# A change to a kernel

A Trainium2 kernel in raw Bass. Each change is traced through the code before it is run; then its result is given, and at the end why.

## The inputs

The reference program's inputs, by name, type and shape:

~~~text
x: float32 [3125, 256]
src: int32 [100000]
dst: int32 [100000]
edge_type_8: int32 [100000]
edge_weight: float32 [100000]
node_vec: float32 [3125]
L0_gnn_W1: float32 [256, 128]
L0_gnn_b1: float32 [128]
L0_gnn_W2: float32 [128, 64]
L0_gnn_b2: float32 [64]
L0_gnn_W3: float32 [64, 128]
L0_gnn_b3: float32 [128]
L0_gnn_W4: float32 [128, 256]
L0_gnn_b4: float32 [256]
L1_gnn_gat_w: float32 [256, 256]
L1_gnn_gat_a_src: float32 [4, 64]
L1_gnn_gat_a_tgt: float32 [4, 64]
L1_gnn_gat_b: float32 [256]
L1_gnn_ln_local_g: float32 [256]
L1_gnn_ln_local_b: float32 [256]
L1_gnn_ln_global_g: float32 [256]
L1_gnn_ln_global_b: float32 [256]
L1_gnn_ln2_g: float32 [256]
L1_gnn_ln2_b: float32 [256]
L1_gnn_in_proj_w: float32 [512, 256]
L1_gnn_conv_w: float32 [256, 4]
L1_gnn_conv_b: float32 [256]
L1_gnn_x_proj_w: float32 [48, 256]
L1_gnn_dt_proj_w: float32 [256, 16]
L1_gnn_dt_proj_b: float32 [256]
L1_gnn_A_log: float32 [256, 16]
L1_gnn_D_param: float32 [256]
L1_gnn_out_proj_w: float32 [256, 256]
L1_gnn_wl: float32 [256, 256]
L1_gnn_wg: float32 [256, 256]
L1_gnn_ff1_w: float32 [512, 256]
L1_gnn_ff1_b: float32 [512]
L1_gnn_ff2_w: float32 [256, 512]
L1_gnn_ff2_b: float32 [256]
L2_gnn_weights: float32 [3, 8, 256, 256]
L2_gnn_roots: float32 [3, 256, 256]
L2_gnn_biases: float32 [3, 256]
L3_gnn_W: float32 [256, 128]
L3_gnn_attn_l: float32 [2, 64]
L3_gnn_attn_r: float32 [2, 64]
L3_gnn_gat_bias: float32 [128]
L3_gnn_lin_W: float32 [128, 256]
L3_gnn_lin_b: float32 [256]
~~~

## The kernel

This version passes the check below. Parts that the changes do not touch are left out, as marked.

~~~python
from contextlib import ExitStack
import concourse.bass as bass
from concourse import mybir
F32, BF16, F16, I32 = mybir.dt.float32, mybir.dt.bfloat16, mybir.dt.float16, mybir.dt.int32
ALU, ACT, AX = mybir.AluOpType, mybir.ActivationFunctionType, mybir.AxisListType
P = 128
N = 3125
D = 256
T = -(-N // P)
NP = T * P
E = 100000
C = -(-E // P)
CT = -(-C // P)
# ... lines 14 to 18 left out
BANKS = [(b, min(b + BANK, NP)) for b in range(0, NP, BANK)]
NEG = -2.0 ** 100
EPS = 1e-5
J = 400
NJ = NP // J
GD = 16
NG = NP // GD
PER = P // GD
W16 = T * GD
RING = 2
Q = 4
WIDE = 4 * J
SLOTS = 7
AHEAD = 3
# ... lines 33 to 38 stand in the diff
class Tick:
    def __init__(self, sem, eng=None):
        self.sem, self.eng, self.n, self.i, self.per, self.base = sem, eng, 0, None, 0, 0
    def loop(self, i, per):
        self.base, self.n, self.i, self.per = self.n, 0, i, per
    def end(self, turns):
        assert self.n == self.per, (self.n, self.per)
        self.n, self.i = self.base + turns * self.per, None
    def value(self):
        return self.n if self.i is None else self.i * self.per + (self.base + self.n)
# ... lines 49 to 60 left out
    def sb(self, name, shape, dt=F32):
        return self.ctx.enter_context(self.nc.sbuf_tensor(f"{self.name}_{name}", shape, dt))
# ... lines 63 to 66 left out
    def sems(self, *names):
        return [self.sem(n) for n in names]
# ... lines 69 to 72 left out
def constants(nc, g):
    with Phase(nc, "const") as ph:
        s_fill, s_sel = ph.sems("fill", "sel")
        num = ph.sb("num", [P, NP], I32)
        off = ph.sb("off", [P, NG], I32)
        base = ph.sb("base", [P, T], I32)
        lanes = ph.sb("lanes", [P, P, Q], I32)
        s_iota, s_cast = ph.sems("iota", "cast")
        block = ph.block()
        @block.gpsimd
        def _(pool):
            nc.gpsimd.memset(g.ident[:, :], 1.0).then_inc(s_fill, 1)
            nc.gpsimd.memset(g.ones[:, :], 1.0)
            nc.gpsimd.memset(g.ones16[:, :], 1.0)
            nc.gpsimd.memset(g.zeros[:, :], 0.0)
            pool.wait_ge(s_fill, 1)
            nc.gpsimd.affine_select(out=g.ident[:, :], in_=g.ident[:, :], compare_op=ALU.is_equal, fill=0.0,
                                    base=0, pattern=[[-1, P]], channel_multiplier=1).then_inc(s_sel, 1)
# ... lines 91 to 97 stand in the diff
        def _(dve):
            dve.wait_ge(s_iota, 4)
# ... lines 100 to 106 stand in the diff
    R = CT - 1
    H = NG // 2
    W = CT * P
    with Phase(nc, "edge") as ph:
        raw = ph.sb("raw", [P, 3, CT, P], I32)
        val = ph.sb("val", [P, 3, CT, P])
        node = ph.sb("node", [P, CT, P])
        ints = ph.sb("ints", [P, 2, W], I32)
        bits = ph.sb("bits", [P, 4, W], I32)
        ends = ph.sb("ends", [P, 2 * CT])
        endsT = ph.sb("endsT", [2 * CT, P])
        row = ph.sb("row", [H, 2, W])
        cnum = ph.sb("cnum", [H, C])
        cnumi = ph.sb("cnumi", [H, C], I32)
        hit = ph.sb("hit", [H, C])
        low = ph.sb("low", [H, C])
# ... lines 123 to 133 left out
        s_fill, s_in, s_val, s_end, s_T, s_Tc, s_st, s_row, s_v, s_io, s_sp, s_fl = ph.sems(
# ... lines 135 to 137 left out
        def _(pool):
            nc.gpsimd.memset(raw[:, :, R, :], PAD).then_inc(s_fill, 1)
            nc.gpsimd.iota(cnumi[:, :], [[1, C]], base=0, channel_multiplier=0).then_inc(s_io, 1)
            nc.gpsimd.iota(edge0i[:, 0:2, :], [[GD * H, 2], [GD, 2]], base=0, channel_multiplier=GD).then_inc(s_io, 1)
            nc.gpsimd.iota(edge0i[:, 2, :], [[2, 2]], base=0, channel_multiplier=2).then_inc(s_io, 1)
        @block.sync
        def _(sp):
# ... lines 145 to 158 left out
            with nc.allow_non_contiguous_dma(reason="400 numbers"):
                for k in range(2):
                    sp.dma_start(dram_span[k, 0:NG].rearrange("(h q) -> q h", q=H), span[:, 0:2, k]).then_inc(s_st, 16)
                    sp.dma_start(dram_span[k, NG:].rearrange("(q o) -> q o", o=1), span[0:NPAIR, 2, k:k + 1]).then_inc(s_st, 16)
# ... lines 163 to 180 left out
        def _(dve):
# ... lines 182 to 184 left out
            nc.vector.tensor_reduce(ends[:, 0:CT], val[:, 1], AX.X, ALU.min)
            nc.vector.tensor_reduce(ends[:, CT:], val[:, 1], AX.X, ALU.max).then_inc(s_end, 1)
            v(nc.vector.tensor_scalar(node[:, R, :], val[:, 2, R, :], float(REL - 1), None, ALU.min))
            v(nc.vector.tensor_copy(val[:, 2, R, :], node[:, R, :]))
            row_number(nc, node[:, :, :], val[:, 0], val[:, 2]).then_inc(s_val, 1)
            dve.wait_ge(s_T, 1)
            nc.vector.tensor_copy(endsT[:, :], pend[:, :]).then_inc(s_Tc, 1)
            dve.wait_ge(s_T, 3)
            nc.vector.tensor_copy(ints[:, 0, :], psum[0][:, 0:W])
            v(nc.vector.tensor_copy(ints[:, 1, :], psum[1][:, 0:W]))
            nc.vector.tensor_scalar(g.dsts[:, :], psum[1][:, 0:W], -float(HALF), None, ALU.add)
# ... lines 196 to 206 stand in the diff
            dve.wait_ge(s_row, 16)
            for h in range(3):
                v(nc.vector.tensor_scalar(tmp[:, :], row[:, 0, 0:C], edge0[:, h, 1:2], None, ALU.is_lt))
                v(nc.vector.scalar_tensor_tensor(hit[:, :], row[:, 1, 0:C], edge0[:, h, 0:1], tmp[:, :], ALU.is_ge, ALU.mult))
                nc.vector.scalar_tensor_tensor(low[:, :], hit[:, :], -1e6, cnum[:, :], ALU.mult, ALU.add)
                v(nc.vector.scalar_tensor_tensor(tmp[:, :], cnum[:, :], 1.0, hit[:, :], ALU.add, ALU.mult))
# ... lines 213 to 216 left out
            first, count, total, ones, upto = (work[:, k, :] for k in range(5))
            low_t, last_t, first_t, some_t, whole_t = (tiles[:, k, :] for k in range(5))
            steps_t, shared_t = g.tile_steps[:, :], g.tile_shared[:, :]
            of_tile = lambda k: flat[:, k, 0:NG].rearrange("o (t q) -> o t q", q=PER)
# ... lines 221 to 246 left out
            for a, b in ((0, NG), (NG, NG + NPAIR)):
                v(nc.vector.tensor_tensor_scan(total[:, a:b], ones[:, a:b], count[:, a:b], 0.0, ALU.mult, ALU.add))
            nc.vector.tensor_copy(g.groups[:, :, 0], first)
            nc.vector.tensor_copy(g.groups[:, :, 1], count)
            nc.vector.tensor_tensor(g.groups[:, :, 2], total, count, ALU.subtract)
def whole(v, nc, x, size):
# ... lines 253 to 255 left out
    v(nc.vector.tensor_scalar(x, x, 2.0 ** 23, None, ALU.subtract))
def first_target_tile(nc, g, later):
    W = CT * P
    NB = NPAIR // PER
    with Phase(nc, "own0") as ph:
        low = ph.sb("low", [P, RING, P, Q], F16)
        high = ph.sb("high", [P, RING, Q // 2, W16, 2], F16)
        numi = ph.sb("numi", [P, W16, 2], I32)
# ... lines 264 to 283 stand in the diff
            nc.vector.tensor_scalar(ints[:, 0, :], g.rows[:, :], REL - 1, None, ALU.bitwise_and)
# ... lines 285 to 310 stand in the diff
                nc.vector.tensor_tensor(slot_of(high, slot).rearrange("p a k n q -> p (a k) n q"),
                                        num1[:, :, :].unsqueeze(1).to_broadcast([P, Q // 2, W16, 2]),
                                        slot_of(mine, slot).rearrange("p a (k q) -> p (a k) q", q=2).unsqueeze(2)
                                        .to_broadcast([P, Q // 2, W16, 2]), ALU.is_equal).then_inc(s_hot, 1)
# ... lines 315 to 321 stand in the diff
            v(nc.vector.tensor_scalar(moved[:, 0:1], steps_t[:, 0:1], 2.0, few[0:1, 0:1], ALU.subtract, ALU.mult))
            v(nc.vector.tensor_tensor(first_t[:, 0:1], first_t[:, 0:1], moved[:, 0:1], ALU.add))
            v(nc.vector.tensor_tensor(steps_t[:, 0:1], steps_t[:, 0:1], moved[:, 0:1], ALU.subtract))
            v(nc.vector.tensor_reduce(turns[:, :], steps_t, AX.X, ALU.add))
            v(nc.vector.tensor_copy(rounds[:, :], turns[:, :]))
            whole(v, nc, rounds[:, :], SLOTS)
            nc.vector.tensor_copy(g.turns[:, :], rounds[:, :])
            v(nc.vector.scalar_tensor_tensor(turns[:, :], rounds[:, :], float(SLOTS), turns[:, :], ALU.mult, ALU.subtract))
# ... lines 330 to 334 left out
            nc.vector.tensor_tensor(g.spans[:, :, 2], total_t, steps_t, ALU.subtract)
            nc.vector.tensor_scalar(g.spans[:, 1:T, 4], steps_t[:, 1:T], float(AHEAD), None, ALU.subtract)
# ... lines 337 to 340 left out
        def _(pe):
            nc.tensor.matmul(flag[:, :], g.ones[0:1, :], g.few[0:1, 0:1], start=True, stop=True).then_inc(s_flag, 1)
            pe.sem_inc(s_used, RING)
            pe.sem_inc(s_copied, 4)
            regs = tile_registers(pe, "pair")
            def group(n, k, first, count, before):
                bank = acc[k % 4]
                pe.wait_ge(s_copied, n + 1)
                nc.tensor.matmul(bank[:, 0:W16], g.zeros[:, 0:P], g.zeros[:, 0:W16], start=True, stop=False)
                with pe.Fori(0, count, 1) as j:
                    slot = pe.snap((before + j) % RING)
                    pe.wait_ge(s_hot, before + j + 1)
# ... lines 353 to 356 left out
                    last.then_inc(s_used, 1)
                nc.tensor.matmul(bank[:, 0:1], g.zeros[:, 0:P], g.zeros[:, 0:1], start=False, stop=True).then_inc(s_sum, 1)
# ... lines 359 to 362 left out
        def _(act):
            act.wait_ge(s_few, 1)
            for n in range(NPAIR):
                act.wait_ge(s_sum, n + 1)
                nc.scalar.activation(counts[:, :, n * GD:(n + 1) * GD], acc[n % 4][:, 0:W16].rearrange("p (h c) -> p h c", c=GD),
                                     ACT.Relu, scale=few[:, 0:1]).then_inc(s_copied, 1)
            act.wait_ge(s_copied, NPAIR + 4)
def in_register(register):
    return bass.RuntimeValue.of_register_unchecked(register)
def span_of(nc, eng, regs, early=1):
# ... lines 373 to 375 left out
    first, count, again = (eng.snap(loaded[k]) for k in (0, 1, 3))
    before, late = (eng.snap(r) for r in counted)
    return (nc.s_assert_within(first, 0, NOWHERE, skip_runtime_bounds_check_because=why),
            nc.s_assert_within(count, early + 1, most, skip_runtime_bounds_check_because=why),
            nc.s_assert_within(before, 0, T * most, skip_runtime_bounds_check_because=why),
            nc.s_assert_within(again, 0, NOWHERE, skip_runtime_bounds_check_because=why),
            nc.s_assert_within(late, 1, most, skip_runtime_bounds_check_because=why))
def step_start(nc, chunk):
    return nc.s_assert_within(chunk, 0, CT * P - G_SUM, skip_runtime_bounds_check_because="spans end near C")
def adjacency(nc, g):
    with Phase(nc, "adj") as ph:
        low = ph.sb("low", [P, RING, P, Q], F16)
        high = ph.sb("high", [P, RING, Q // 2, W16, 2], F16)
        numi = ph.sb("numi", [P, W16, 2], I32)
        num1 = ph.sb("num1", [P, W16, 2], F16)
        mine = ph.sb("mine", [P, RING, Q], F16)
# ... lines 392 to 400 left out
        s_io, s_num, s_mine, s_hot, s_used, s_sum, s_copied, s_strip, s_tp, s_miss, s_post, s_v, s_m, s_mt = ph.sems(
            "io", "num", "mine", "hot", "used", "sum", "copied", "strip", "tp", "miss", "post", "v", "m", "mt")
# ... lines 403 to 407 left out
        block = ph.block()
        def tiles(eng, step):
            step(0, 0, 0)
            with eng.Fori(0, T // 2, 1) as i:
                step(2 * i + 1, 1, i)
                step(2 * i + 2, 0, i + 1)
        @block.vector
# ... lines 415 to 431 stand in the diff
                nc.vector.tensor_tensor(slot_of(high, slot).rearrange("p a k n q -> p (a k) n q"),
                                        num1[:, :, :].unsqueeze(1).to_broadcast([P, Q // 2, W16, 2]),
                                        slot_of(mine, slot).rearrange("p a (k q) -> p (a k) q", q=2).unsqueeze(2)
                                        .to_broadcast([P, Q // 2, W16, 2]), ALU.is_equal).then_inc(s_hot, 1)
# ... lines 436 to 442 stand in the diff
            nc.vector.tensor_reduce(g.outdeg[:, :], deg[:, 0:W16].rearrange("p (t d) -> p t d", d=GD), AX.X, ALU.add).then_inc(s_v, 1)
            dve.wait_ge(s_v, 3)
            nc.vector.tensor_reduce(most[:, :], g.outdeg[:, :], AX.X, ALU.max).then_inc(s_m, 1)
            dve.wait_ge(s_mt, 2)
            nc.vector.tensor_reduce(most[0:1, :], acc[0][0:1, 0:P], AX.X, ALU.max).then_inc(s_v, 1)
            dve.wait_ge(s_v, 4)
            nc.vector.tensor_scalar(most[0:1, :], most[0:1, :], 256.0, 1.0, ALU.is_ge, ALU.add).then_inc(s_v, 1)
            dve.wait_ge(s_v, 5)
            nc.vector.tensor_scalar(g.strips_before[:, :], g.numbers[0:1, 0:32], float(HALF), most[0:1, 0:1], ALU.add, ALU.mult)
            nc.vector.tensor_scalar(g.few[:, :], most[0:1, 0:1], -1.0, 2.0, ALU.mult, ALU.add)
            nc.vector.tensor_scalar(g.low_tiles[:, :], most[0:1, 0:1], float(T - 1), float(T - 2), ALU.mult, ALU.subtract)
# ... lines 454 to 459 stand in the diff
            regs = tile_registers(pe, "group")
            pe.sem_inc(s_copied, 4)
            pe.sem_inc(s_miss, 2)
            nc.tensor.matmul(deg[:, 0:W16], g.zeros[:, 0:P], g.zeros[:, 0:W16], start=True, stop=False)
            def group(n, k, first, count, before):
                bank = acc[k % 4]
                pe.wait_ge(s_copied, n + 1)
                nc.tensor.matmul(bank[:, 0:W16], g.zeros[:, 0:P], g.zeros[:, 0:W16], start=True, stop=False)
                with pe.Fori(0, count, 1) as j:
                    slot = pe.snap((before + j) % RING)
                    pe.wait_ge(s_hot, before + j + 1)
                    for i in range(Q):
                        last = nc.tensor.matmul(bank[:, 0:W16], low[:, bass.ds(slot, 1), :, i].rearrange("p a n -> p (a n)"),
                                                high[:, bass.ds(slot, 1), i // 2, :, i % 2].rearrange("p a n -> p (a n)"),
                                                start=False, stop=False)
                    last.then_inc(s_used, 1)
                nc.tensor.matmul(bank[:, 0:1], g.zeros[:, 0:P], g.zeros[:, 0:1], start=False, stop=True).then_inc(s_sum, 1)
# ... lines 477 to 507 left out
        def _(act):
# ... lines 509 to 516 left out
            def step(t, u, i):
                after = not isinstance(t, int)
                for k in range(PER):
                    if k == 0:
                        act.wait_ge(s_adjst[u], i * 16)
                    act.wait_ge(s_sum, t * PER + (k + 1))
                    nc.scalar.copy(counts[u][:, :, k * GD:(k + 1) * GD],
                                   acc[k % 4][:, 0:W16].rearrange("p (t d) -> p t d", d=GD)).then_inc(s_copied, 1)
                    if after and 1 <= k <= NBK:
                        missing(t - 1, 1 - u, k - 1, i if u else i - 1)
                act.wait_ge(s_copied, t * PER + (PER + 4))
# ... lines 528 to 538 left out
        def _(sp):
            columns = lambda a: a.rearrange("p s d -> p (s d)")
            def stored(t, u):
                a = t * P if isinstance(t, int) else sp.snap(t * P)
                need = t + 1 if isinstance(t, int) else sp.snap(t + 1)
                copied = t * PER + (PER + 4) if isinstance(t, int) else sp.snap(t * PER + (PER + 4))
                sp.wait_ge(s_copied, copied)
# ... lines 546 to 683 left out
def aggregate(nc, name, g, F, y, out, beside=None, y_dram=None):
    U = 5
    W = 3 * F
    with Phase(nc, name) as ph:
# ... lines 688 to 694 left out
        s_y, s_split, s_sum, s_out, s_v = ph.sems("y", "split", "sum", "out", "v")
# ... lines 696 to 701 left out
        def _(sp):
            if y_dram is not None:
                sp.dma_start(y[:, :, :], nodes(y_dram)).then_inc(s_y, 16)
            with sp.Fori(0, T // U, 1) as i:
                count, before = strips_of(sp, i)
# ... lines 707 to 713 left out
        def _(pe):
# ... lines 715 to 718 left out
            with pe.Fori(0, T // U, 1) as i:
                count, before = strips_of(pe, i)
                for u in range(U):
# ... lines 722 to 730 left out
                    nc.tensor.matmul(acc[u][:, 0:W], g.zeros[:, 0:P], g.zeros[:, 0:W], start=False, stop=True).then_inc(s_sum, 1)
        @block.scalar
        def _(act):
            with act.Fori(0, T // U, 1) as i:
                for u in range(U):
                    act.wait_ge(s_sum, i * U + (u + 1))
                    nc.scalar.copy(sums[:, bass.ds(i * U + u, 1), :].rearrange("p t w -> p (t w)"),
                                   acc[u][:, 0:W]).then_inc(s_out, 1)
        @block.vector
        def _(dve):
# ... lines 741 to 746 left out
            nc.vector.tensor_tensor(part(2), rest[:, :, :], part(1), ALU.subtract).then_inc(s_split, 1)
# ... lines 748 to 793 left out
    def act(self, nc, act, x, before=None):
# ... lines 795 to 810 left out
def load_x(nc, g, x, x_dram, later):
    with Phase(nc, "loadx") as ph:
# ... lines 813 to 818 left out
        s_z, s_in, s_st, s_v, s_d = ph.sems("z", "in", "st", "v", "d")
        s_ld, s_low, s_ind, s_sum, s_lst, s_h = ph.sems("ld", "low", "ind", "sum", "lst", "h")
# ... lines 821 to 823 left out
        def _(dve):
            nc.vector.memset(buf[:, whole, :], 0.0).then_inc(s_z, 1)
            trips = dve.value_load(g.low_tiles[0:1, 0:1], min_val=1, max_val=T)
            with dve.Fori(0, trips, 1) as i:
# ... lines 828 to 830 left out
                nc.vector.tensor_tensor(low[:, :, :], counts[:, :, :], high[:, :, :], ALU.subtract).then_inc(s_low, 1)
# ... lines 832 to 836 left out
                nc.vector.tensor_tensor(g.indeg[:, bass.ds(i, 1)], g.indeg[:, bass.ds(i, 1)], ind[:, 0:1], ALU.add).then_inc(s_sum, 1)
            dve.wait_ge(s_sum, trips)
# ... lines 839 to 842 left out
        def _(pe):
            trips = pe.value_load(g.low_tiles[0:1, 0:1], min_val=1, max_val=T)
            with pe.Fori(0, trips, 1) as i:
                pe.wait_ge(s_low, i + 1)
                pe.wait_ge(s_sum, i)
# ... lines 848 to 851 left out
        def _(act):
            trips = act.value_load(g.low_tiles[0:1, 0:1], min_val=1, max_val=T)
            with act.Fori(0, trips, 1) as i:
                a = act.snap(i * P)
                below = act.snap(i * P + NP)
                act.wait_ge(s_sum, i)
# ... lines 858 to 874 left out
def gcn_stack(nc, g, x_dram, ranking, W1, b1, W2, b2, W3, b3, W4, b4, x_out):
    F = 64
    with Phase(nc, "gcn") as top:
# ... lines 878 to 925 left out
        with Phase(nc, "gcns") as st:
# ... lines 927 to 963 left out
            with Phase(nc, "gcno") as ph:
# ... lines 965 to 1007 left out
                def _(dve):
# ... lines 1009 to 1012 left out
                    def before(_, a, b):
                        mine = [k for k, pr in enumerate(pairs) if a <= pr[0] < b]
                        for k in mine:
                            pr = pairs[k]
                            dve.wait_ge(s_m, k + 1)
                            nc.vector.tensor_tensor(w[:, pr[0]:pr[-1] + 1, :],
                                                    mm[k % 2][:, 0:len(pr) * D].rearrange("p (t d) -> p t d", d=D),
                                                    b4r[:, :].unsqueeze(1).to_broadcast([P, len(pr), D]), ALU.add).then_inc(s_r, 1)
                        dve.wait_ge(s_r, mine[-1] + 1)
                        v(nc.vector.scalar_tensor_tensor(x[:, a:b, :], w[:, a:b, :], 0.0, x[:, a:b, :], ALU.max, ALU.add))
                    norm.dve(nc, dve, v, x, before=before, done=s_o)
class Ranking:
# ... lines 1025 to 1029 left out
        self.before = ph.sb("before", [P, NP], BF16)
# ... lines 1031 to 1033 left out
        self.s_v = ph.sems("v0", "v1", "v2", "v3")
        self.noise = noise
    def keys(self):
        nc, g, key = self.nc, self.g, self.key
        whole = N // P
        with Phase(nc, "rankk") as ph:
# ... lines 1040 to 1044 left out
            s_in, s_k, s_st, s_kc, s_io, s_t, s_z = ph.sems("in", "k", "st", "kc", "io", "t", "z")
            block = ph.block()
            @block.gpsimd
            def _(pool):
                nc.gpsimd.iota(owni[:, :], [[P, T]], base=-HALF, channel_multiplier=1).then_inc(s_io, 1)
# ... lines 1050 to 1066 left out
            def _(dve):
# ... lines 1068 to 1071 left out
                dve.wait_ge(s_io, 1)
# ... lines 1073 to 1092 left out
def score_rows(nc, name, g, H, extra, row_dram, col0=0):
    W = extra.shape[2]
    half = [(0, 13), (13, T)]
    with Phase(nc, name) as ph:
# ... lines 1097 to 1101 left out
        def _(pe):
            for k, (a, b) in enumerate(half):
                nc.tensor.transpose(tp[k][0:(b - a) * W, :], extra[:, a:b, :].rearrange("p t c -> p (t c)"), g.ident[:, :]).then_inc(s_t, 1)
        @block.vector
        def _(dve):
            for k, (a, b) in enumerate(half):
                dve.wait_ge(s_t, k + 1)
                nc.vector.tensor_copy(rows[k][0:(b - a) * W, :], tp[k][0:(b - a) * W, :]).then_inc(s_c, 1)
        @block.sync
        def _(sp):
            for k, (a, b) in enumerate(half):
                sp.wait_ge(s_c, k + 1)
                for t in range(a, b):
                    sp.dma_start(row_dram[:, t * P:(t + 1) * P], rows[k][(t - a) * W:(t - a + 1) * W, :]).then_inc(s_st, 16)
            sp.wait_ge(s_st, 16 * T)
def attention(nc, name, g, H, pr_dram, scores, agg_dram, by_target, side=None):
    with Phase(nc, name) as top:
# ... lines 1119 to 1123 left out
        with Phase(nc, f"{name}m") as ph:
# ... lines 1125 to 1129 left out
            s_row, s_used, s_v, s_x = ph.sems("row", "used", "v", "x")
# ... lines 1131 to 1138 left out
            def _(sp):
                sp.dma_start(srow[:, :, :].rearrange("p h n -> p (h n)"),
                             row(rows_dram[0:H, :].rearrange("h n -> (h n)"))).then_inc(s_row, 16)
                def step(t, i, u):
                    a = sp.snap(t * P) if not isinstance(t, int) else t * P
                    need = sp.snap(t + 1) if not isinstance(t, int) else t + 1
                    sp.wait_ge(s_used, need)
# ... lines 1146 to 1152 left out
            def _(dve):
                dve.wait_ge(s_row, 16)
                dve.sem_inc(s_used, 2)
                def step(t, i, u):
# ... lines 1157 to 1164 left out
                    nc.vector.tensor_copy(best[:, bass.ds(t, 1), :].rearrange("p a h -> p (a h)"), top4[:, u, :]).then_inc(s_used, 1)
# ... lines 1166 to 1170 left out
                dve.wait_ge(s_used, T + 2)
# ... lines 1172 to 1184 left out
        with Phase(nc, f"{name}x") as ph:
# ... lines 1186 to 1195 left out
            NB = WIDE // J
# ... lines 1197 to 1199 left out
            s_z, s_e, s_w, s_used, s_out = ph.sems("z", "e", "w", "used", "out")
# ... lines 1201 to 1207 left out
            def _(sp):
# ... lines 1209 to 1219 left out
                for q, (c, at, s) in enumerate(spots):
                    u = q % U
                    if q >= U:
                        sp.wait_ge(s_used, q - U + 1)
# ... lines 1224 to 1226 left out
            def _(dve):
# ... lines 1228 to 1242 left out
                def scores_of(q):
                    c, at, s = spots[q]
                    if q >= U:
                        dve.wait_ge(s_used, q - U + 1)
# ... lines 1247 to 1263 left out
            def _(act):
# ... lines 1265 to 1275 left out
                def end(n):
                    c, at, _ = spots[n * T]
                    act.wait_ge(s_used, (n + 1) * T)
# ... lines 1279 to 1312 left out
        s_t, s_o, s_v = ph.sems("t", "o", "v")
# ... lines 1314 to 1379 left out
class SortedInput:
# ... lines 1381 to 1383 left out
    def beside(self, ph, block):
# ... lines 1385 to 1393 left out
        NB = len(BANKS)
# ... lines 1395 to 1538 left out
def mamba(nc, g, raw_dram, z_dram, conv_w, conv_b, x_w, dt_w, dt_b, A_log, D_par, out_w, ym_dram):
    S, R, K = 16, 16, 4
    dbc_dram = nc.dram_tensor("dbc", (R + 2 * S, NP), F32).ap()
    xc_dram = nc.dram_tensor("conv_x", (2, P, NP), F32).ap()
    with Phase(nc, "mam") as top:
# ... lines 1544 to 1628 left out
        with Phase(nc, "mamb") as mid:
            yT = mid.sb("yT", [P, 2, NP])
            for ct in range(2):
                with Phase(nc, f"mamb{ct}") as ph:
# ... lines 1633 to 1663 left out
                    def _(dve):
                        for s in range(S):
                            B, C, k = 2 * s, 2 * s + 1, s % 2
# ... lines 1667 to 1674 left out
                            dve.wait_ge(s_bc[C % RING3], 16 * (C // RING3 + 1))
                            nc.vector.tensor_tensor(st[k][:, :], hs[:, :], bc[C % RING3][:, :], ALU.mult).then_inc(s_hc, 1)
# ... lines 1677 to 1734 left out
        s_in, s_row, s_v, s_o, s_st = ph.sems("in", "row", "v", "o", "st")
# ... lines 1736 to 1923 left out
        s_in, s_row, s_v, s_o, s_st = ph.sems("in", "row", "v", "o", "st")
# ... lines 1925 to 1988 left out
def gather_sum(nc, name, g, table, own, near, out=None, then=None):
    B, R = G_SUM, SLOTS
    WIDE = (REL + 1) * D
    NC = REL // 2
    with Phase(nc, name) as ph:
# ... lines 1994 to 1996 left out
        hot = ph.sb("hot", [P, R, P, B], BF16)
# ... lines 1998 to 2000 left out
        s_landed, s_at, s_lane, s_hot, s_free, s_seen, s_sum, s_part, s_res = ph.sems(
# ... lines 2002 to 2020 left out
        pair = lambda n: slice(2 * n, 2 * n + 2)
# ... lines 2022 to 2047 left out
        def _(dve):
            dve.sem_inc(s_res, 1)
            def ask(batch, chunk):
                c = step_start(nc, chunk)
                slot = dve.snap(batch % R)
                dve.wait_ge(s_landed, batch + 1)
                nc.vector.tensor_copy(at[:, bass.ds(dve.snap(slot * B), B)], g.rows[:, bass.ds(c, B)]).then_inc(s_at, 1)
            def mark(visit, chunk, t):
                c = step_start(nc, chunk)
                slot = dve.snap(visit % R)
                mine = lane[:, bass.ds(slot, 1), :]
                dve.wait_ge(s_seen, visit + 1)
                nc.vector.tensor_scalar(mine.rearrange("p a q -> p (a q)"), g.dsts[:, bass.ds(c, B)],
                                        g.tile_base[:, bass.ds(t, 1)], None, ALU.subtract).then_inc(s_lane, 1)
                dve.wait_ge(s_lane, visit + 1)
                nc.vector.tensor_tensor(hot[:, bass.ds(slot, 1), :, :].rearrange("p a n q -> p (a n) q"), g.lanes[:, :, :],
                                        mine.to_broadcast([P, P, B]), ALU.is_equal).then_inc(s_hot, 1)
            def evict(t, u, i, bank):
                dve.wait_ge(s_sum, t + 1)
# ... lines 2067 to 2073 left out
            def split(t, u):
# ... lines 2075 to 2077 left out
                for n in range(NC):
                    dve.wait_ge(s_hi, t * NC + (n + 1))
                    dve.wait_ge(s_low, t * NC)
                    nc.vector.tensor_tensor(rest[n][:, :, :], product(n), prod[u][:, pair(n), 0, :], ALU.subtract).then_inc(s_rest, 1)
                for n in range(NC):
                    dve.wait_ge(s_mid, t * NC + (n + 1))
                    nc.vector.tensor_tensor(prod[u][:, pair(n), 2, :], rest[n][:, :, :], prod[u][:, pair(n), 1, :],
                                            ALU.subtract).then_inc(s_low, 1)
            regs = span_registers(dve, name)
            def ask_early(t, early):
                load_span(dve, g, t, regs)
                first, count, before, again, late = span_of(nc, dve, regs, early)
                for j in range(early):
                    ask(before + j, first + j * B)
            def visits_while_asking(t, early):
                first, count, before, again, late = span_of(nc, dve, regs, early)
# ... lines 2094 to 2096 left out
            def visits_asked_before(t, early):
                first, count, before, again, late = span_of(nc, dve, regs, early)
                for j in range(early):
                    mark(before + t + (late + j), first + (late + j) * B, t)
            def step(t, u, i, early, early_next, bank):
                first, count, before, again, late = span_of(nc, dve, regs, early)
# ... lines 2103 to 2123 left out
        def _(pe):
# ... lines 2125 to 2130 left out
            def add(visit, slot, bank, start=False, frees=False):
                marked = pe.snap(visit % R)
                pe.wait_ge(s_hot, visit + 1)
# ... lines 2134 to 2141 left out
            def gathered(batch, visit, bank, start=False, frees=True):
                pe.wait_ge(s_landed, batch + (R + 1))
                add(visit, pe.snap(batch % R), bank, start, frees)
            def end(bank):
                nc.tensor.matmul(bank[:, 0:1], g.zeros[:, 0:P], g.zeros[:, 0:1], start=False, stop=True).then_inc(s_sum, 1)
# ... lines 2147 to 2168 left out
            regs = span_registers(pe, name)
            load_span(pe, g, 0, regs)
            first, count, before, again, late = span_of(nc, pe, regs)
# ... lines 2172 to 2175 left out
            def step(t, u, i):
                load_span(pe, g, t, regs)
                first, count, before, again, late = span_of(nc, pe, regs)
# ... lines 2179 to 2201 left out
        def _(act):
# ... lines 2203 to 2206 left out
            def step(t, u, i):
# ... lines 2208 to 2221 left out
                for n in range(NC):
                    act.wait_ge(s_mm, t * NC + (n + 1))
                    nc.scalar.copy(prod[u][:, pair(n), 0, :], product(n)).then_inc(s_hi, 1)
                for n in range(NC):
                    act.wait_ge(s_rest, t * NC + (n + 1 + NC))
                    nc.scalar.copy(prod[u][:, pair(n), 1, :], rest[n][:, :, :]).then_inc(s_mid, 1)
# ... lines 2228 to 2239 left out
def last_attention(nc, g, x_dram, W, a_l, a_r, bias, lin_w, lin_b, out):
    H = 2
    F = H * 64
# ... lines 2243 to 2245 left out
    with Phase(nc, "las") as top:
# ... lines 2247 to 2256 left out
        with Phase(nc, "laso") as ph:
# ... lines 2258 to 2298 left out
            def _(dve):
# ... lines 2300 to 2303 left out
                for k, pr in enumerate(pairs):
                    dve.wait_ge(s_m, k + 1)
                    nc.vector.tensor_tensor(o[:, pr[0]:pr[-1] + 1, :],
                                            mm[k % 2][:, 0:len(pr) * D].rearrange("p (t d) -> p t d", d=D),
                                            lr[:, :].unsqueeze(1).to_broadcast([P, len(pr), D]), ALU.add).then_inc(s_r, 1)
# ... lines 2309 to 2314 left out
def tile_registers(eng, name):
    return ([eng.alloc_register(f"{name}{k}") for k in range(3 * PER)],
            [eng.alloc_register(f"{name}_before{k}") for k in range(PER)])
def groups_of(nc, eng, g, t, regs):
    loaded, counted = regs
    eng.reg_load(loaded, g.groups[0:1, bass.ds(t * PER, PER), :].rearrange("o n k -> o (n k)"))
    why = "made by edge_tables within these bounds"
    most = -(-C // Q)
    spans = []
    for k in range(PER):
        eng.reg_alu(counted[k], loaded[3 * k + 2], 0, ALU.max)
        first, count, before = in_register(loaded[3 * k]), in_register(loaded[3 * k + 1]), in_register(counted[k])
        spans.append((nc.s_assert_within(first, 0, C - 1, skip_runtime_bounds_check_because=why),
                      nc.s_assert_within(count, 1, most, skip_runtime_bounds_check_because=why),
                      nc.s_assert_within(before, 0, NG * most, skip_runtime_bounds_check_because=why)))
    return spans
# ... lines 2331 to 2341 left out
def first_table(nc, name, g, x_dram, w, bias, own, table, near):
    NC = REL // 2
    with Phase(nc, name) as ph:
# ... lines 2345 to 2359 left out
        pair = lambda n: slice(2 * n, 2 * n + 2)
# ... lines 2361 to 2418 left out
        def _(act):
# ... lines 2420 to 2422 left out
            def step(t, i, u):
# ... lines 2424 to 2428 left out
                act.dma_start(part[u][:, :, :], near_rows(g, t * P if isinstance(t, int) else act.snap(t * P))).then_inc(s_part[u], 16)
                for n in range(NC):
                    act.wait_ge(s_mm, t * NC + (n + 1))
                    nc.scalar.copy(prod[u][:, pair(n), 0, :], product(n)).then_inc(s_hi, 1)
                for n in range(NC):
                    act.wait_ge(s_rest, t * NC + (n + 1 + NC))
                    nc.scalar.copy(prod[u][:, pair(n), 1, :], rest[n][:, :, :]).then_inc(s_mid, 1)
# ... lines 2436 to 2440 left out
        def _(dve):
            def step(t, i, u):
                dve.wait_ge(s_root, t + 1)
                nc.vector.tensor_tensor(own[:, bass.ds(t, 1), :].rearrange("p a d -> p (a d)"), mo[:, :], bias, ALU.add).then_inc(s_own, 1)
                for n in range(NC):
                    dve.wait_ge(s_hi, t * NC + (n + 1))
                    dve.wait_ge(s_low, t * NC)
                    nc.vector.tensor_tensor(rest[n][:, :, :], product(n), prod[u][:, pair(n), 0, :], ALU.subtract).then_inc(s_rest, 1)
                for n in range(NC):
                    dve.wait_ge(s_mid, t * NC + (n + 1))
                    nc.vector.tensor_tensor(prod[u][:, pair(n), 2, :], rest[n][:, :, :], prod[u][:, pair(n), 1, :],
                                            ALU.subtract).then_inc(s_low, 1)
# ... lines 2453 to 2466 left out
def load_span(eng, g, t, regs):
    loaded, (before, late) = regs
# ... lines 2469 to 2471 left out
def program(nc, x, src, dst, kind, noise, gcn, local, ssm, mix, rel, last, out):
    ctx = ExitStack()
    with ctx:
        g = Shared()
        def sb(name, shape, dt=F32):
            return ctx.enter_context(nc.sbuf_tensor(f"g_{name}", shape, dt))
        def dram(name, shape, dt=F32):
            return nc.dram_tensor(name, shape, dt).ap()
        g.ident = sb("ident", [P, P])
        g.ones = sb("ones", [P, P])
# ... lines 2482 to 2491 stand in the diff
        g.tile_base = sb("tile_base", [P, T])
        g.lanes = sb("lanes", [P, P, Q], F16)
        g.low_tiles = sb("low_tiles", [1, 1], I32)
        g.outdeg = sb("outdeg", [P, T])
        g.dsts = sb("dsts", [P, CT * P], F16)
        g.rows = sb("rows", [P, CT * P], I32)
        g.spans = sb("spans", [1, T, 5], I32)
# ... lines 2499 to 2540 left out
_FIRST = ['x', 'src', 'dst', 'edge_type_8', 'node_vec']
# ... lines 2542 to 2547 left out
def kernel(**inputs):
# ... lines 2549 to 2561 left out
    first = given(_FIRST)
# ... lines 2563 to 2567 left out
~~~

## The check

Each version is built for the chip and then run in the instruction-level simulator with its race detector on. The run must end, and the outputs must be finite and agree with the reference within bounds. A version can fail by a data race, a semaphore race, a deadlock, NaN or inf, wrong values, a read of memory that it has not written, or a refusal by the build. The simulator fills memory that was never written with NaN and refuses most reads of bytes that still belong to an earlier tile. The race detector takes semaphore waits and drains, with what follows from them, as order. Queue order serves between TensorE's matmuls and transposes, except in the row-tile case below; on another engine it does not order a compute instruction's write after an earlier compute instruction's read, whatever the distance. It also counts as data races, when nothing orders them, two engines on one PSUM bank and 32-partition quadrant, reads included; two matmuls from different row tiles of one tiling mode into one bank and quadrant; and two Pool instructions in which different Q7 cores both read or both write the same 16 partitions, the cores being counted from each operand's start partition. A wait on an engine's compute instruction covers its earlier compute instructions. Most reads of SBUF or PSUM bytes last written under another tensor's name are refused, padding included.

## Change 1, to the kernel above

~~~diff
--- before.py
+++ after.py
@@ -33,6 +33,8 @@
 NOWHERE = 788
 PIECES = 3
 NPAIR = P // 2
+SPREAD = 7
+STEP = 0.25
 NONE = 2.0 ** 13
 class Shared:
     pass
@@ -91,7 +93,7 @@
             pool.wait_ge(s_sel, 1)
             nc.gpsimd.tensor_copy(g.ident16[:, :], g.ident[:, :])
             nc.gpsimd.iota(num[:, :], [[1, NP]], base=-HALF, channel_multiplier=0).then_inc(s_iota, 1)
-            nc.gpsimd.iota(off[:, :], [[1, NG]], base=0, channel_multiplier=0).then_inc(s_iota, 1)
+            nc.gpsimd.iota(off[:, :], [[1 << SPREAD, NG]], base=0, channel_multiplier=0).then_inc(s_iota, 1)
             nc.gpsimd.iota(base[:, :], [[P, T]], base=-HALF, channel_multiplier=0).then_inc(s_iota, 1)
             nc.gpsimd.iota(lanes[:, :, :], [[1, P], [0, Q]], base=0, channel_multiplier=0).then_inc(s_iota, 1)
         @block.vector
@@ -100,7 +102,7 @@
             nc.vector.tensor_copy(g.tile_base[:, :], base[:, :]).then_inc(s_cast, 1)
             nc.vector.tensor_copy(g.lanes[:, :, :], lanes[:, :, :]).then_inc(s_cast, 1)
             nc.vector.tensor_copy(g.numbers[:, :], num[:, :]).then_inc(s_cast, 1)
-            nc.vector.tensor_copy(g.group_number[:, :], off[:, :]).then_inc(s_cast, 1)
+            nc.vector.tensor_copy(g.group_base[:, :], off[:, :]).then_inc(s_cast, 1)
 def edge_tables(nc, g, src, dst, kind):
     full = E // P
     tail = E - full * P
@@ -196,11 +198,11 @@
             nc.vector.tensor_scalar(bits[:, 0, :], ints[:, 0, :], P - 1, None, ALU.bitwise_and)
             nc.vector.tensor_scalar(bits[:, 1, :], ints[:, 0, :], 3, ~(GD - 1), ALU.logical_shift_right, ALU.bitwise_and)
             nc.vector.tensor_scalar(bits[:, 2, :], ints[:, 1, :], GD - 1, None, ALU.bitwise_and)
-            v(nc.vector.tensor_scalar(bits[:, 3, :], ints[:, 1, :], 4, None, ALU.logical_shift_right))
+            v(nc.vector.tensor_scalar(bits[:, 3, :], ints[:, 1, :], 4, SPREAD, ALU.logical_shift_right, ALU.logical_shift_left))
             nc.vector.tensor_copy(g.key_lo[:, :], bits[:, 0, :])
-            nc.vector.scalar_tensor_tensor(g.key_hi[:, :], bits[:, 1, :], 1.0, bits[:, 2, :], ALU.add, ALU.add)
-            nc.vector.tensor_copy(g.key_group[:, 0:C], bits[:, 3, 0:C])
-            nc.vector.memset(g.key_group[:, C:], -1.0)
+            v(nc.vector.scalar_tensor_tensor(g.keys[:, :], bits[:, 1, :], 1.0, bits[:, 2, :], ALU.add, ALU.add))
+            v(nc.vector.scalar_tensor_tensor(g.keys[:, 0:C], g.keys[:, 0:C], STEP, bits[:, 3, 0:C], ALU.mult, ALU.add))
+            nc.vector.memset(g.keys[:, C:], -1.0)
             dve.wait_ge(s_io, 3)
             nc.vector.tensor_copy(cnum[:, :], cnumi[:, :])
             v(nc.vector.tensor_copy(edge0[:, :, :], edge0i[:, :, :]))
@@ -264,20 +266,31 @@
         num1 = ph.sb("num1", [P, W16, 2], F16)
         mine = ph.sb("mine", [P, RING, Q], F16)
         ints = ph.sb("ints", [P, 4, W], I32)
-        key_high = ph.sb("key_high", [P, W], F16)
-        key_pair = ph.sb("key_pair", [P, W], F16)
+        keys = ph.sb("keys", [P, W])
         few = ph.sb("few", [P, 1])
         tiles = ph.sb("tiles", [1, 4, T])
         turns, rounds = ph.sb("turns", [1, 1]), ph.sb("rounds", [1, 1])
         counts = later.counts
         acc = [ph.ps(f"acc{k}", [P, BANK]) for k in range(4)]
         flag = ph.ps("flag", [P, 1])
-        s_io, s_num, s_v, s_flag, s_few, s_mine, s_hot, s_used, s_sum, s_copied = ph.sems(
-            "io", "num", "v", "flag", "few", "mine", "hot", "used", "sum", "copied")
+        s_io, s_num, s_v, s_keys, s_flag, s_few, s_mine, s_hot, s_used, s_sum, s_copied = ph.sems(
+            "io", "num", "v", "keys", "flag", "few", "mine", "hot", "used", "sum", "copied")
         block = ph.block()
         @block.gpsimd
         def _(pool):
             nc.gpsimd.iota(numi[:, :, :], [[1, W16], [0, 2]], base=1, channel_multiplier=0).then_inc(s_io, 1)
+            regs = tile_registers(pool, "pair")
+            def keys_of_group(n, first, before, j):
+                c = step_start(nc, first + j * Q)
+                slot = pool.snap((before + j) % RING)
+                pool.wait_ge(s_used, before + j + 1)
+                nc.gpsimd.tensor_tensor(mine[:, bass.ds(slot, 1)].rearrange("p a q -> p (a q)"), keys[:, bass.ds(c, Q)],
+                                        g.group_base[:, bass.ds(n, 1)].to_broadcast([P, Q]), ALU.subtract).then_inc(s_mine, 1)
+            pool.wait_ge(s_keys, 1)
+            with pool.Fori(0, NB, 1) as t:
+                for k, (first, count, before) in enumerate(groups_of(nc, pool, g, t + T, regs)):
+                    with pool.Fori(0, count, 1) as j:
+                        keys_of_group(t * PER + k, first, before, j)
         @block.vector
         def _(dve):
             v = Tick(s_v, dve)
@@ -285,26 +298,25 @@
             nc.vector.tensor_scalar(ints[:, 1, :], g.rows[:, :], 6, ~(GD - 1), ALU.logical_shift_right, ALU.bitwise_and)
             v(nc.vector.tensor_scalar(ints[:, 2, :], g.dsts[:, :], float(HALF), None, ALU.add))
             v(nc.vector.tensor_scalar(ints[:, 3, :], ints[:, 2, :], 1, 3, ALU.bitwise_and, ALU.logical_shift_left))
-            v(nc.vector.tensor_scalar(ints[:, 2, :], ints[:, 2, :], 1, None, ALU.logical_shift_right))
-            nc.vector.tensor_copy(key_pair[:, 0:C], ints[:, 2, 0:C])
-            nc.vector.memset(key_pair[:, C:], -1.0)
+            v(nc.vector.tensor_scalar(ints[:, 2, :], ints[:, 2, :], 1, SPREAD, ALU.logical_shift_right, ALU.logical_shift_left))
             v(nc.vector.tensor_tensor(ints[:, 0, :], ints[:, 0, :], ints[:, 3, :], ALU.add))
-            v(nc.vector.scalar_tensor_tensor(key_high[:, :], ints[:, 0, :], 1.0, ints[:, 1, :], ALU.add, ALU.add))
+            v(nc.vector.scalar_tensor_tensor(keys[:, :], ints[:, 0, :], 1.0, ints[:, 1, :], ALU.add, ALU.add))
+            v(nc.vector.scalar_tensor_tensor(keys[:, 0:C], keys[:, 0:C], STEP, ints[:, 2, 0:C], ALU.mult, ALU.add))
+            v(nc.vector.tensor_scalar(keys[:, 0:C], keys[:, 0:C], 2.0 ** 15, None, ALU.min))
+            v(nc.vector.memset(keys[:, C:], -1.0))
+            dve.sem_inc(s_keys, 1)
             dve.wait_ge(s_io, 1)
-            nc.vector.tensor_copy(num1[:, :, :], numi[:, :, :]).then_inc(s_num, 1)
+            nc.vector.tensor_scalar(num1[:, :, :], numi[:, :, :], STEP, None, ALU.mult).then_inc(s_num, 1)
             dve.wait_ge(s_flag, 1)
             nc.vector.tensor_scalar(g.tile_base[:, 0:1], flag[:, :], NONE, -float(HALF), ALU.mult, ALU.add)
             nc.vector.tensor_copy(few[:, :], flag[:, :]).then_inc(s_few, 1)
             dve.wait_ge(s_num, 1)
             regs = tile_registers(dve, "pair")
             slot_of = lambda a, slot: a[:, bass.ds(slot, 1)]
-            def batch(n, first, before, j):
+            def batch(first, before, j):
                 c = step_start(nc, first + j * Q)
                 slot = dve.snap((before + j) % RING)
                 dve.wait_ge(s_used, before + j + 1)
-                nc.vector.scalar_tensor_tensor(slot_of(mine, slot).rearrange("p a q -> p (a q)"), key_pair[:, bass.ds(c, Q)],
-                                               g.group_number[:, bass.ds(n, 1)], key_high[:, bass.ds(c, Q)],
-                                               ALU.is_equal, ALU.mult).then_inc(s_mine, 1)
                 nc.vector.tensor_tensor(slot_of(low, slot).rearrange("p a n q -> p (a n) q"), g.lanes[:, :, :],
                                         g.key_lo[:, bass.ds(c, Q)].unsqueeze(1).to_broadcast([P, P, Q]), ALU.is_equal)
                 dve.wait_ge(s_mine, before + j + 1)
@@ -315,7 +327,7 @@
             with dve.Fori(0, NB, 1) as t:
                 for k, (first, count, before) in enumerate(groups_of(nc, dve, g, t + T, regs)):
                     with dve.Fori(0, count, 1) as j:
-                        batch(t * PER + k, first, before, j)
+                        batch(first, before, j)
             moved, total_t, ones, low_t = (tiles[:, k, :] for k in range(4))
             first_t, steps_t, shared_t = g.tile_first[:, :], g.tile_steps[:, :], g.tile_shared[:, :]
             v(nc.vector.memset(ones, 1.0))
@@ -415,17 +427,14 @@
         def _(dve):
             nc.vector.memset(far[:, :], 2.0 ** 100).then_inc(s_v, 1)
             dve.wait_ge(s_io, 1)
-            nc.vector.tensor_copy(num1[:, :, :], numi[:, :, :]).then_inc(s_num, 1)
+            nc.vector.tensor_scalar(num1[:, :, :], numi[:, :, :], STEP, None, ALU.mult).then_inc(s_num, 1)
             dve.wait_ge(s_num, 1)
             regs = tile_registers(dve, "group")
             slot_of = lambda a, slot: a[:, bass.ds(slot, 1)]
-            def batch(n, first, before, j):
+            def batch(first, before, j):
                 c = step_start(nc, first + j * Q)
                 slot = dve.snap((before + j) % RING)
                 dve.wait_ge(s_used, before + j + 1)
-                nc.vector.scalar_tensor_tensor(slot_of(mine, slot).rearrange("p a q -> p (a q)"), g.key_group[:, bass.ds(c, Q)],
-                                               g.group_number[:, bass.ds(n, 1)], g.key_hi[:, bass.ds(c, Q)],
-                                               ALU.is_equal, ALU.mult).then_inc(s_mine, 1)
                 nc.vector.tensor_tensor(slot_of(low, slot).rearrange("p a n q -> p (a n) q"), g.lanes[:, :, :],
                                         g.key_lo[:, bass.ds(c, Q)].unsqueeze(1).to_broadcast([P, P, Q]), ALU.is_equal)
                 dve.wait_ge(s_mine, before + j + 1)
@@ -436,7 +445,7 @@
             with dve.Fori(0, T, 1) as t:
                 for k, (first, count, before) in enumerate(groups_of(nc, dve, g, t, regs)):
                     with dve.Fori(0, count, 1) as j:
-                        batch(t * PER + k, first, before, j)
+                        batch(first, before, j)
             dve.wait_ge(s_post, T)
             dve.wait_ge(s_mt, 1)
             nc.vector.tensor_copy(g.indeg[:, :], ind[:, 0:T]).then_inc(s_v, 1)
@@ -454,6 +463,17 @@
         @block.gpsimd
         def _(pool):
             nc.gpsimd.iota(numi[:, :, :], [[1, W16], [0, 2]], base=1, channel_multiplier=0).then_inc(s_io, 1)
+            regs = tile_registers(pool, "group")
+            def keys_of_group(n, first, before, j):
+                c = step_start(nc, first + j * Q)
+                slot = pool.snap((before + j) % RING)
+                pool.wait_ge(s_used, before + j + 1)
+                nc.gpsimd.tensor_tensor(mine[:, bass.ds(slot, 1)].rearrange("p a q -> p (a q)"), g.keys[:, bass.ds(c, Q)],
+                                        g.group_base[:, bass.ds(n, 1)].to_broadcast([P, Q]), ALU.subtract).then_inc(s_mine, 1)
+            with pool.Fori(0, T, 1) as t:
+                for k, (first, count, before) in enumerate(groups_of(nc, pool, g, t, regs)):
+                    with pool.Fori(0, count, 1) as j:
+                        keys_of_group(t * PER + k, first, before, j)
         @block.tensor
         def _(pe):
             pe.sem_inc(s_used, RING)
@@ -2482,10 +2502,9 @@
         g.zeros = sb("zeros", [P, BANK], BF16)
         g.numbers = sb("numbers", [P, NP], F16)
         g.ones16 = sb("ones16", [P, 1], BF16)
-        g.group_number = sb("group_number", [P, NG])
+        g.group_base = sb("group_base", [P, NG])
         g.key_lo = sb("key_lo", [P, CT * P], F16)
-        g.key_hi = sb("key_hi", [P, CT * P], F16)
-        g.key_group = sb("key_group", [P, CT * P], F16)
+        g.keys = sb("keys", [P, CT * P])
         g.groups = sb("groups", [1, NG + NPAIR, 3], I32)
         g.few = sb("few", [1, 1])
         g.tile_first, g.tile_steps, g.tile_shared = (sb(f"tile_{n}", [1, T]) for n in ("first", "steps", "shared"))
~~~

### Trace

1. Diff walk.
 - Constants: `SPREAD = 7` and `STEP = 0.25` are new.
 - `constants`: the `off` iota steps by 128, and its cast goes to `g.group_base`.
 - `edge_tables`: `bits[:, 3]` gains a left shift. `g.key_hi` and `g.key_group` merge into fp32 `g.keys`.
 - `own0`: `keys` replaces `key_high` and `key_pair`, semaphore `s_keys` is added, a Pool loop writes `mine`, the DVE chain changes, `num1` is scaled, and the DVE `mine` write goes.
 - `adj`: the same move of `mine` to Pool, with `num1` scaled.
 - `program`: two F16 tensors become one F32 tensor, and one is renamed.

2. Constants. N=3125, so T=25, NP=3200, NG=200, PER=8, W16=400. C=782, CT=7, and each key row has 896 columns. `off` holds 0, 128, ..., 25472, all exact in fp32. The cast still carries `.then_inc(s_cast, 1)`, so that count stays. The waited `s_iota` total remains four.

3. The key in `edge_tables`. `bits[:, 1]` is (src>>3)&~15, at most 24*16=384. `bits[:, 2]` is at most 15. The first `scalar_tensor_tensor` therefore gives h in 1..400. The second gives 0.25h + 128*(dst>>4). A real key is at most 195*128+100=25060 in quarters, about 17 bits, which is exact in the fp32 ALU. Both shift ops act on int32 with integer immediates, the form that the `bits[:, 1]` line also takes.

4. Is the in-place chain ordered? The Trainium skill page on the VectorE says that its DRAIN does not make a same-engine read-after-write safe. The printed uses, such as `v(...node...)` followed by `v(nc.vector.tensor_copy(val..., node...))`, show `v` as increment and wait, although its body is left out. Here the `bits[:, 3]` write, the first keys write and the second keys write are all under `v`. The waits also cover the earlier `bits` writes. The memset of `g.keys[:, C:]` follows the waited full-width write, and the next `v` calls cover it.

5. Does the subtraction select exactly the old edges? For group n, `mine = keys - 128n`.
 - Same group: 0.25..100, and 400 quarters fit in F16's 11 bits exactly.
 - Next group: at least 128.25.
 - Previous group: at most -128+100=-28.
 - Columns 782 to 895: -1-128n, negative.
 `num1` is 0.25..100 exactly. Rounding of 128.25 or more to F16 cannot reach 100. The match set equals the old one for real edges.

6. Padding edges inside chunk 781: only 32 of its 128 edges are real. PAD's value stands in left-out lines. A pad with group at or above 200 has a key of at least 25600, and a larger h only moves it upward, so for n up to 199 the difference is at least 128 and does not match. Could F16 overflow? That needs a pad group near 511, so a PAD above about 8190. Even then an infinity compares unequal, though it would appear along the way. The printed lines do not settle PAD.

7. `own0` keys. `ints[:, 0]` is rel + 8*(dst&1), and `ints[:, 1]` is 16 times the source tile if the row number is src*8+rel. h is again 1..400. `ints[:, 2]` becomes (dst>>1)*128. For dst=3124 this is 1562*128=199936, beyond F16's range. The `2.0 ** 15, None, ALU.min` line caps it at 32768. Pairs 0..63 have keys up to 63*128+100=8164, untouched by the cap. Capped minus 8064 is still 24704, so there is no false match. `ints[:, 3]` reads `ints[:, 2]` under `v` before the in-place shift, and every later producer is also under `v`.

8. Handoff of `keys` to Pool. `v(nc.vector.memset(keys[:, C:], -1.0))` waits, then `dve.sem_inc(s_keys, 1)`. Is this a sequencer increment that fires too early? The preceding wait holds it until the memset and all earlier writes finish. Pool has `pool.wait_ge(s_keys, 1)` before its loop. That closes the new read.

9. Ring by hand, RING=2, `pe.sem_inc(s_used, RING)` gives 2.
 - Batch 0: Pool waits s_used>=1, writes slot 0, s_mine=1. DVE writes low slot 0, waits s_mine>=1, writes high, s_hot=1. PE then adds one to s_used, making 3.
 - Batch 1: Pool waits for 2, already met, slot 1.
 - Batch 2: Pool waits for 3 before rewriting slot 0. PE's increment to 3 comes after its `wait_ge(s_hot, 1)`, which comes after DVE's read of mine slot 0. The write-after-read is ordered.
 - Batch 57: Pool waits for 58, that is 56 PE increments, batches 0..55 finished, and slot 1 was last used by batch 55.
 - The last batch B-1 waits for B, which needs batches up to B-3. No wait is beyond supply.
 Pool's write of a slot after its own write two batches earlier is ordered by the same chain through DVE's `s_mine` wait.

10. Can a different increment meet DVE's wait on `s_mine`? Only Pool raises it, one per batch, in one loop order. `before` is an exclusive scan of `count`, and the scan runs separately over (0, NG) and (NG, NG+NPAIR). Both engines therefore start at 0 in each phase. When Pool is one ahead it touches the other slot.

11. Loop indices. `own0`: NB=8, `t + T` gives group rows 200..263, while the base index `t * PER + k` is 0..63. `adj`: t=0..24 gives 0..199. These match the removed DVE indices. `g.groups` is written in the edge phase and not rewritten in printed `own0` or `adj` lines. Phase closing lines are unseen.

12. Pool operand legality. `mine`, `keys` and `group_base` are all SBUF, with no PSUM. Shapes are [P,4], [P,4] and [P,1] broadcast to [P,4]. fp32 inputs with F16 output follow the ordinary fp32 elementwise path. All start at partition 0 and span 128, so each Q7 core keeps its own partitions, and the skill's warning about a core reading another's output is not met. Pool allocates 32 registers per phase. The register limit is not stated, and DVE and PE allocate the same sets in the passing code, which is suggestive only.

13. DVE side after removal. The `s_used` wait now guards `low` and `high`. The `s_mine` wait remains and has its producer on Pool. `num1` is a tensor_scalar multiply of int32 by 0.25 and retains `s_num`.

14. Deadlock check in `own0`: Pool issues its iota before waiting for `s_keys`. DVE raises `s_keys` before waiting for `s_io` and `s_flag`. PE needs nothing of Pool before the flag matmul. There is no cycle. In `adj` the iota also precedes the loop.

15. Space: two rows of 896 F16 equal one row of 896 F32, 3584 bytes, globally and in `own0`. Growth is zero.

16. Weighing. No failure was found in what is printed. What remains is the unseen PAD magnitude and the builder's register supply on Pool. The riskiest access is Pool's rewrite of a `mine` slot that DVE reads; `pool.wait_ge(s_used, before + j + 1)` closes it through PE's `s_hot` wait. The forecast is that this version passes.

Verdict before the run: it passes the check (chance of passing: 84 in 100).

### Result

The version passed the check.

## Why change 1 passed

A near version produced NaN or inf:

~~~text
NonfiniteError: adj_mine has 102400 nonfinite elements, 50%
~~~

From that version to this one:

~~~diff
--- before.py
+++ after.py
@@ -34,5 +34,6 @@
 PIECES = 3
 NPAIR = P // 2
-SPREAD = 9
+SPREAD = 7
+STEP = 0.25
 NONE = 2.0 ** 13
 class Shared:
@@ -201,5 +202,5 @@
             nc.vector.tensor_copy(g.key_lo[:, :], bits[:, 0, :])
             v(nc.vector.scalar_tensor_tensor(g.keys[:, :], bits[:, 1, :], 1.0, bits[:, 2, :], ALU.add, ALU.add))
-            v(nc.vector.tensor_tensor(g.keys[:, 0:C], g.keys[:, 0:C], bits[:, 3, 0:C], ALU.add))
+            v(nc.vector.scalar_tensor_tensor(g.keys[:, 0:C], g.keys[:, 0:C], STEP, bits[:, 3, 0:C], ALU.mult, ALU.add))
             nc.vector.memset(g.keys[:, C:], -1.0)
             dve.wait_ge(s_io, 3)
@@ -301,9 +302,10 @@
             v(nc.vector.tensor_tensor(ints[:, 0, :], ints[:, 0, :], ints[:, 3, :], ALU.add))
             v(nc.vector.scalar_tensor_tensor(keys[:, :], ints[:, 0, :], 1.0, ints[:, 1, :], ALU.add, ALU.add))
-            v(nc.vector.tensor_tensor(keys[:, 0:C], keys[:, 0:C], ints[:, 2, 0:C], ALU.add))
+            v(nc.vector.scalar_tensor_tensor(keys[:, 0:C], keys[:, 0:C], STEP, ints[:, 2, 0:C], ALU.mult, ALU.add))
+            v(nc.vector.tensor_scalar(keys[:, 0:C], keys[:, 0:C], 2.0 ** 15, None, ALU.min))
             v(nc.vector.memset(keys[:, C:], -1.0))
             dve.sem_inc(s_keys, 1)
             dve.wait_ge(s_io, 1)
-            nc.vector.tensor_copy(num1[:, :, :], numi[:, :, :]).then_inc(s_num, 1)
+            nc.vector.tensor_scalar(num1[:, :, :], numi[:, :, :], STEP, None, ALU.mult).then_inc(s_num, 1)
             dve.wait_ge(s_flag, 1)
             nc.vector.tensor_scalar(g.tile_base[:, 0:1], flag[:, :], NONE, -float(HALF), ALU.mult, ALU.add)
@@ -426,5 +428,5 @@
             nc.vector.memset(far[:, :], 2.0 ** 100).then_inc(s_v, 1)
             dve.wait_ge(s_io, 1)
-            nc.vector.tensor_copy(num1[:, :, :], numi[:, :, :]).then_inc(s_num, 1)
+            nc.vector.tensor_scalar(num1[:, :, :], numi[:, :, :], STEP, None, ALU.mult).then_inc(s_num, 1)
             dve.wait_ge(s_num, 1)
             regs = tile_registers(dve, "group")
~~~

The place most easily broken is the range of Pool's output. `mine` is F16, while `keys` and `group_base` are F32, and `ALU.subtract` writes the whole difference, not only the matching ones. The highest base is 199·128 = 25472. A column past C therefore gives at worst -1 - 25472 = -25473, and a real key is at most 25060, so both are finite in F16 (largest value 65504, from the number format).

The near version's `SPREAD = 9` makes the top base 199·512 = 101888. The same tail column gives -101889, which F16 turns into an infinity. The message names `adj_mine`, half nonfinite. The count fits DVE's read of `mine`, broadcast to `[P, Q // 2, W16, 2]`: that is 204800 elements, and 102400 of them are two of the batch's four columns over all 128 partitions. With C = 782, a batch that starts at column 780 would hold exactly two tail columns. The message does not name the columns, so that they are the tail ones is inferred.

With spacing 128 the raw h of 1..400 would run into the next groups. `STEP` shrinks it to 0.25..100, and `num1` is scaled to match. Multiples of 0.25 up to 100 are exact in F16, so `is_equal` still selects the same edges. In `own0` the pair part reaches 1562·128 = 199936, and `2.0 ** 15, None, ALU.min` caps it at 32768. The ring is ordered by `pool.wait_ge(s_used, before + j + 1)`, through PE's wait on `s_hot`.

On a chip. No chip run of this version is shown, and a pass in the simulator leaves that open.

The trace in hindsight. The forecast was right. Step 3 with its 25060, step 5 with the exact quarters and step 7 with the 32768 cap decided it, and step 9 closed the ring. There is a gap, however. Step 5 writes -1-128n as "negative" without setting -25473 against F16's range. Step 6 ties infinity to padding alone, and step 16 calls the slot rewrite the riskiest access, although the near run failed on range. Steps 6 and 12 rested on unseen matter, PAD and Pool's register supply. Step 4 relied on the unprinted body of `v`. The pass settles for this run that padding gave no infinity, that 32 registers were available on Pool, and that the chain was ordered.

To carry over. When a compare is replaced by a subtraction stored in F16, compute the largest and smallest difference over every column read, tail and padding included, against the F16 limit, and check that scaled keys stay exact and apart between groups.
